# A change to a kernel

A Trainium2 kernel in raw Bass. Each change is traced through the code before it is run; then its result is given, and at the end why.

## The inputs

From the reference program:

~~~python
kernel_name = 'mk_vit_tower_cls_d2_tok_img1024_r4_7c70e9'
~~~

The reference program's inputs, by name, type and shape:

~~~text
x: float32 [32, 3, 96, 96]
cls_tok: float32 [1, 1, 256]
L0_tok_W: float32 [256, 768]
L0_tok_b: float32 [256]
L0_tok_cls_token: float32 [1, 1, 256]
L0_tok_pos_embed: float32 [1, 37, 256]
L0_attn_Wq: float32 [256, 256]
L0_attn_Wk: float32 [256, 256]
L0_attn_Wv: float32 [256, 256]
L0_attn_Wo: float32 [256, 256]
L0_ffn_w_gate: float32 [8, 256]
L0_ffn_w_in: float32 [8, 1024, 256]
L0_ffn_w_out: float32 [8, 256, 1024]
L1_attn_Wq: float32 [256, 256]
L1_attn_bq: float32 [256]
L1_attn_Wk: float32 [256, 256]
L1_attn_bk: float32 [256]
L1_attn_Wv: float32 [128, 256]
L1_attn_bv: float32 [128]
L1_attn_Wqv: float32 [512, 256]
L1_attn_bqv: float32 [512]
L1_attn_Ws: float32 [1, 48]
L1_attn_bs: float32 [1]
L1_attn_Wf: float32 [256, 256]
L1_attn_bf: float32 [256]
L1_attn_Wr1: float32 [512, 256]
L1_attn_br1: float32 [512]
L1_attn_Wr2: float32 [256, 512]
L1_attn_br2: float32 [256]
L1_attn_g1: float32 [256]
L1_attn_b1: float32 [256]
L1_attn_g2: float32 [256]
L1_attn_b2: float32 [256]
L1_ffn_W_fc: float32 [1024, 256]
L1_ffn_ln_w: float32 [1024]
L1_ffn_ln_b: float32 [1024]
L1_ffn_W_proj: float32 [256, 1024]
~~~

## The kernel

This version passes the check below. Parts that the changes do not touch are left out, as marked.

~~~python
from contextlib import ExitStack
import numpy as np
import concourse.bass as bass
from concourse import mybir
F32 = mybir.dt.float32
F32R = mybir.dt.float32r
BF16 = mybir.dt.bfloat16
ALU = mybir.AluOpType
ACT = mybir.ActivationFunctionType
AX = mybir.AxisListType.X
B, IMG, PATCH, CIN = 32, 96, 16, 3
D, H, HD, E, HID = 256, 16, 16, 8, 1024
S = (IMG // PATCH) ** 2 + 2
G = 3
R = G * S
T = -(-B // G)
LAST_SKIP = (G * T - B) * S
P = 128
NP = CIN * PATCH * PATCH // P
DC = D // P
HC = HID // P
RK = 8
QK = 32
HF = H // 2
VW = RK * HD
VE = VW + RK + 1
EPS = 1e-5
LOG_ZERO = -30000.0
# ... lines 29 to 35 stand in the diff
RW = BS + 1
A_P, A_QKV, A_O, A_END = np.cumsum([0, NP * D, DC * 3 * D, DC * D]).tolist()
W2 = VW + RK + H
C_QK, C_V, C_G, C_F, C_R1, C_R2, C_END = np.cumsum([0, DC * 2 * D, DC * W2, DC * E, DC * D, DC * 2 * D, 4 * D]).tolist()
CHUNK = C_END // E
PV_GROUPS = [(0, 3), (3, 3), (6, 3), (9, 3), (12, 2), (14, 2)]
GS = 12
MS = 11
def constants():
    c = np.zeros((P, CW), np.float32)
    c[:, CI:CI + P] = np.eye(P)
    p = np.arange(P)
    c[:, CH:CH + HF] = p[:, None] // HD == np.arange(HF)
    c[:, CB:CB + G] = np.where(p[:, None] // S == np.arange(G), 0.0, LOG_ZERO)
    c[:, CT:CT + E * E] = (np.arange(E)[None, :] < np.arange(E)[:, None]).astype(np.float32).ravel()
    inv = (np.float32(1.0) / np.float32(10000.0) ** (np.arange(0, HD, 2, dtype=np.float32) / np.float32(HD)))
    ang = (p % S).astype(np.float32)[:, None] * inv.astype(np.float32)[None, :]
# ... lines 53 to 59 stand in the diff
def since(eng, sem, value):
    if not isinstance(value, int) or value > 0:
        eng.wait_ge(sem, value)
def vit_tower(nc, x_tiles, consts, vectors, rows, w_a, w_c, wqv, w_in, w_out, fc, proj, lnw, out):
    with ExitStack() as ctx:
        def sb(name, shape, dt=F32):
            return ctx.enter_context(nc.sbuf_tensor(name, shape, dt))
        def sems(names):
            return [ctx.enter_context(nc.semaphore(n)) for n in names.split()]
        cst = sb("cst", [P, CW])
# ... lines 70 to 73 left out
        wa = sb("wa", [P, 2, A_END], F32R)
        wc = sb("wc", [P, 2, C_END], F32R)
        we_h = sb("we_h", [P, DC, E, D], F32R)
        we_l = sb("we_l", [P, DC, E, D], F32R)
        ebuf = sb("ebuf", [P, 2, HC * D])
# ... lines 79 to 82 left out
        k_exp = sb("k_exp", [P, 2, HF, R])
        q_exp = sb("q_exp", [P, 2, G, R + S])
        sc = sb("sc", [P, H, S])
# ... lines 86 to 94 left out
        x2 = sb("x2", [P, D])
        r2 = sb("r2", [P, D])
        x3 = sb("x3", [P, D])
# ... lines 98 to 100 left out
        cmask = sb("cmask", [P, HF * S], BF16)
        half = sb("half", [P, 1])
        ones = sb("ones", [P, P])
        small = sb("small", [P, 6 * 20])
        smax = sb("smax", [P, H])
        rinv0 = sb("rinv0", [P, H])
        gl = sb("gl", [P, 8, E])
        g8 = sb("g8", [P, 2, E, E])
        qvs = sb("qvs", [P, T, H])
        cb = sb("cb", [P, H])
        vtab = sb("vtab", [P, VW + RK])
# ... lines 112 to 118 stand in the diff
        qk_rows = raw[:, T * D:(T + 2) * D]
        r_rows = raw[:, (T + 2) * D:(T + 4) * D]
        ptf = pt[:].rearrange("p h r -> p (h r)")
        r32 = x_raw[:, 0:4 * R]
        y4 = x_raw[:, 4 * R:6 * R].rearrange("p (c r) -> p c r", c=DC)
        rh = xs[:, 0, 0:4 * R].rearrange("p (j r) -> p j r", j=4)
        rl = xs[:, 1, 0:4 * R].rearrange("p (j r) -> p j r", j=4)
# ... lines 126 to 136 stand in the diff
        score = ctx.enter_context(nc.psum_tensor("score", [P, 2, 512], F32))
        tb = [ctx.enter_context(nc.psum_tensor(f"tb{i}", [P, 512], F32)) for i in range(2)]
        bz = ctx.enter_context(nc.psum_tensor("bz", [P, 512], F32))
        bk2 = lambda i: score[:, i, :]
        cst_in, vec_in, row_in, wp_in, wqkv_in, wo_in, wc_in, wqv_in, x_in, expert_in, fc_in, lnw_in, stored = sems(
            "cst_in vec_in row_in wp_in wqkv_in wo_in wc_in wqv_in x_in expert_in fc_in lnw_in stored")
        init, table, wa_hi, wa_lo, wc_split, x_split, prep, prep_mm = sems(
            "init table wa_hi wa_lo wc_split x_split prep prep_mm")
        patch_mm, embedded, qkv_mm, roped_parts, roped, v0_ready, qkT_mm = sems(
            "patch_mm embedded qkv_mm roped_parts roped v0_ready qkT_mm")
        q_ready, k_ready, s_mm, s_max, shifted, exps, pt_mm, pt_even, pt_odd = sems(
            "q_ready k_ready s_mm s_max shifted exps pt_mm pt_even pt_odd")
        pv0_mm, rinv0_ready, o_ready, wo_mm, res0 = sems("pv0_mm rinv0_ready o_ready wo_mm res0")
        combined, we_hi, we_lo = sems("combined we_hi we_lo")
        gate_mm, gate_step, gate_exp, moe_mm, moe_scaled, moe_acc = sems(
            "gate_mm gate_step gate_exp moe_mm moe_scaled moe_acc")
        qk1_mm, v1_mm, qk1_out, qkT1_mm, v1_ready, v1_moved, pv1_mm, pv1_out, mix_step, mix_exp, x1_kept = sems(
# ... lines 154 to 161 stand in the diff
            return dict(stat=stat, rstd=rstd, normed=normed, at=small[:, at * 20:(at + 1) * 20])
        def turn_place(name):
            mm, hi, lo = sems(f"{name}_mm {name}_hi {name}_lo")
            return dict(mm=mm, hi=hi, lo=lo)
        nA, n1, n2, n3, n4 = (norm_place(f"norm{i}", i) for i in range(5))
        nD = norm_place("normD", 5)
        tA, tO, t1, t2, t3, t4, tD = (turn_place(n) for n in ("xT", "oT", "c1T", "c2T", "attT", "c3T", "dT"))
        aff2, aff4 = sems("aff2 aff4")
        dve_passed, gp_passed = sems("dve_passed gp_passed")
        block = ctx.enter_context(nc.Block())
        @block.sync
        def _(sp):
            sp.dma_start(x_raw[:], x_tiles[0]).then_inc(x_in, 16)
            sp.dma_start(raw[:, A_P:A_QKV], w_a[:, A_P:A_QKV]).then_inc(wp_in, 16)
            sp.dma_start(row[:], rows).then_inc(row_in, 16)
            sp.dma_start(cst[:], consts).then_inc(cst_in, 16)
            sp.dma_start(raw[:, A_QKV:A_O], w_a[:, A_QKV:A_O]).then_inc(wqkv_in, 16)
            sp.dma_start(raw[:, A_O:A_END], w_a[:, A_O:A_END]).then_inc(wo_in, 16)
            sp.dma_start(vec[:], vectors).then_inc(vec_in, 16)
            sp.dma_start(ptf[:, 0:4 * D], wqv).then_inc(wqv_in, 16)
            def load_expert(e):
                sp.dma_start(ebuf[:, 0, :], w_in[e]).then_inc(expert_in, 16)
                sp.dma_start(ebuf[:, 1, :], w_out[e]).then_inc(expert_in, 16)
            def load_x(t):
                sp.wait_ge(x_split, 2 * t)
                sp.dma_start(x_raw[:], x_tiles[t]).then_inc(x_in, 16)
            load_expert(0)
            sp.wait_ge(wa_hi, 3)
            sp.wait_ge(wa_lo, 3)
            sp.dma_start(raw[:], w_c).then_inc(wc_in, 16)
            load_x(1)
            with sp.Fori(1, E) as t:
                load_x(t + 1)
                sp.wait_ge(combined, t)
                load_expert(t)
            load_x(E + 1)
            load_x(E + 2)
# ... lines 199 to 206 stand in the diff
            sp.wait_ge(done, T)
            sp.dma_start(out[B * S - (R - LAST_SKIP):B * S, :], h[LAST_SKIP:R, T - 1, :]).then_inc(stored, 16)
            sp.wait_ge(stored, 16 * T)
        @block.gpsimd
        def _(gp):
            gp.memset(half[:], -0.5).then_inc(init, 1)
            gp.memset(ones[:], 1.0).then_inc(init, 1)
            gp.memset(q_exp[:], 0.0).then_inc(init, 1)
            gp.memset(v0[:], 1.0).then_inc(init, 1)
            gp.memset(v1[:], 1.0).then_inc(init, 1)
            def split_x(t):
# ... lines 218 to 222 left out
                gp.tensor_tensor(xs[:, 1, :], x_raw[:], xs[:, 0, :].bitcast(F32), ALU.subtract).then_inc(x_split, 1)
            def rstd(n, t, sem=None):
                gp.wait_ge(n["stat"], 3 * t + 3)
                gp.tensor_tensor(n["at"][0:R, 9:10], n["at"][0:R, 8:9], half[0:R], ALU.pow).then_inc(n["rstd"], 1)
            def a_step(t, split=True):
# ... lines 228 to 232 left out
                gp.tensor_tensor(rq[0:R], rc[0:R], rs[0:R], ALU.add).then_inc(roped, 1)
# ... lines 234 to 237 left out
            def a_step_wc(t):
# ... lines 239 to 242 left out
                gp.tensor_tensor(wc[:, 1, part], raw[:, part], wc[:, 0, part].bitcast(F32), ALU.subtract).then_inc(wc_split, 1)
# ... lines 244 to 248 left out
            def c1_add(t, experts):
                for e in experts:
# ... lines 251 to 255 left out
                    gp.tensor_tensor(h[0:R, t, :], h[0:R, t, :], scaled[0:R, e % 4, :], ALU.add).then_inc(moe_acc, 1)
            def c2_keep(t):
                gp.wait_ge(n2["normed"], t + 1)
                stand(gp, gp_passed)
                gp.tensor_tensor(x1b[0:R, t, :], x1[0:R], row[0:R, BF:BF + D], ALU.add).then_inc(x1_kept, 1)
            def c3_h(t):
                gp.wait_ge(n4["normed"], t + 1)
                gp.tensor_tensor(r2[0:R], r2[0:R], row[0:R, BR2:BR2 + D], ALU.add).then_inc(h_r2, 1)
                gp.wait_ge(h_r2, 2 * t + 1)
                stand(gp, gp_passed)
                gp.tensor_tensor(h[0:R, t, :], h[0:R, t, :], r2[0:R], ALU.add).then_inc(h_r2, 1)
# ... lines 267 to 279 left out
                if on[4]:
                    c3_h(i - 4)
                if on[1]:
                    c1_add(i - 1, range(4, E))
            for i in range(5):
                c_step(i, 0, i)
            with gp.Fori(5, T) as i:
                c_step(i, 0, 4)
            for i in range(T, T + 4):
                c_step(i, i - T + 1, 4)
# ... lines 290 to 296 stand in the diff
            gp.wait_ge(bw_ready, 1)
            def d_step(i, first, last):
                on = [first <= k <= last for k in range(3)]
                if on[0]:
                    rstd(nD, i)
                if on[1]:
                    d2(i - 1)
            for i in range(3):
                d_step(i, 0, i)
            with gp.Fori(3, T) as i:
# ... lines 307 to 309 left out
        def _(act):
            for i, (a, b, s) in enumerate(((A_P, A_QKV, wp_in), (A_QKV, A_O, wqkv_in), (A_O, A_END, wo_in))):
                act.wait_ge(s, 16)
                act.activation(wa[:, 0, a:b], raw[:, a:b], ACT.Copy).then_inc(wa_hi, 1)
            def turn_hi(tp, xh, src, t, free=None):
# ... lines 315 to 317 left out
                act.activation(xh[:], src, ACT.Copy).then_inc(tp["hi"], 1)
            def two(x):
                return x.rearrange("p (c r) -> p c r", c=DC)
            def affine_hi(tp, aff, y, xh, src, g, b, t, free):
                act.wait_ge(tp["mm"], t + 1)
                since(act, tp["lo"], t)
                for c in range(DC):
                    act.activation(y[:, c, :], src[:, c, :], ACT.Identity, bias=vec[:, b + c:b + c + 1],
                                   scale=vec[:, g + c:g + c + 1]).then_inc(aff, 1)
                act.wait_ge(aff, 2 * t + 2)
                since(act, *free)
                act.activation(xh[:], y[:], ACT.Copy).then_inc(tp["hi"], 1)
            def a1_x(t):
                turn_hi(tA, xth[0], two(bk[0][:, 256:256 + 2 * R]), t, (qkv_mm, t))
            def a1_v(t):
                act.wait_ge(qkv_mm, t + 1)
                since(act, pv0_mm, t)
                act.activation(v0[0:R, :, 0:HD], bk[2][0:R, 0:D].rearrange("p (h d) -> p h d", h=H),
                               ACT.Copy).then_inc(v0_ready, 1)
            def a1_q(t):
                act.wait_ge(qkT_mm, t + 1)
                since(act, s_mm, t)
                for f in range(2):
                    act.activation(qd(f),
                                   bk[2][:, f * R:(f + 1) * R].rearrange("p (b s) -> p b s", b=G),
                                   ACT.Copy).then_inc(q_ready, 1)
            def qd(f):
                return q_exp[:, f, :, 0:S]
            def softmax_exp(n):
                act.wait_ge(shifted, 2 * n + 2)
                since(act, pt_mm, 4 * n)
                for b in range(G):
                    act.activation(p_exp[0:R, :, b * S:(b + 1) * S], sc[0:R], ACT.Exp,
                                   bias=cst[0:R, CB + b:CB + b + 1], scale=SCALE).then_inc(exps, 1)
            def pt_out(n, free, groups):
                for g in groups:
# ... lines 354 to 356 left out
                    act.activation(pt[0:R, 4 * g:4 * g + 4, :], tb[g % 2][0:R, 0:4 * R].rearrange("p (h r) -> p h r", h=4),
                                   ACT.Copy).then_inc(pt_odd if g % 2 else pt_even, 1)
            def a2_o(t):
                turn_hi(tO, xth[1], two(bk2(1)[:, 0:2 * R]), t, (wo_mm, t))
            def expert_hi(e):
                act.wait_ge(combined, e + 1)
                act.activation(we_h[:, :, e, :], bz[:].rearrange("p (m n) -> p m n", m=DC), ACT.Copy).then_inc(we_hi, 1)
# ... lines 364 to 391 left out
            def c2_x(t):
                affine_hi(t2, aff2, y2, xth[1], two(tb[0][:, 0:2 * R]), G1, B1, t, (v1_mm, t))
            def c2_rows(t):
                act.wait_ge(qk1_mm, t + 1)
                since(act, qkT1_mm, t)
                act.activation(qk_rows[0:R], tb[1][0:R, :], ACT.Copy).then_inc(qk1_out, 1)
            def c3_rows(t):
                act.wait_ge(wr1_mm, t + 1)
                since(act, r1T_mm, t)
                act.activation(r_rows[0:R], bz[0:R, :], ACT.Copy).then_inc(wr1_out, 1)
            def c2_q(t):
                act.wait_ge(qkT1_mm, t + 1)
                for f in range(2):
                    act.activation(qd(f), tb[0][:, f * R:(f + 1) * R].rearrange("p (b s) -> p b s", b=G),
# ... lines 406 to 411 left out
            def c2_pv(t, groups):
                for g in groups:
# ... lines 414 to 417 left out
                    act.activation(o1[0:R, h0:h0 + k, :],
                                   score[0:R, g % 2, 0:k * VE].rearrange("p (h d) -> p h d", h=k), ACT.Copy).then_inc(pv1_out, 1)
# ... lines 420 to 422 left out
            def c3_att(t):
                turn_hi(t3, xth[2], two(bz[:, 0:2 * R]), t, (wr1_mm, t))
            def c3_x(t):
                affine_hi(t4, aff4, y4, xth[2], two(bz[:, 0:2 * R]), G2, B2, t, (wf_mm, t + 1))
            def c3_relu(t):
                act.wait_ge(r1T_mm, t + 1)
                since(act, relu_lo, t)
                for j in range(4):
                    act.activation(r32[:, j * R:(j + 1) * R], bz[:, j * R:(j + 1) * R], ACT.Relu,
                                   bias=vec[:, BR1 + j:BR1 + j + 1]).then_inc(relu_32, 1)
            def c1_scale(t, pairs):
                for p in pairs:
                    act.wait_ge(moe_mm, 4 * t + p + 1)
                    act.wait_ge(gate_step, GS * t + GS)
                    for e in (2 * p, 2 * p + 1):
                        since(act, moe_acc, E * t + e - 3)
                        act.activation(scaled[0:R, e % 4, :], bk[1 + p % 2][0:R, (e % 2) * D:(e % 2 + 1) * D], ACT.Copy,
                                       scale=gl[0:R, 7, e:e + 1]).then_inc(moe_scaled, 1)
# ... lines 441 to 471 left out
                if on[2]:
                    softmax_exp(i - 2 + T)
                if on[1]:
                    c1_scale(i - 1, (3,))
                if on[0]:
                    c1_x(i)
            for i in range(5):
                c_step(i, 0, i)
            with act.Fori(5, T) as i:
# ... lines 481 to 493 stand in the diff
                    act.wait_ge(gT_mm, 2 * t + q + 1)
                    if q == 0:
                        since(act, proj_mm, t)
                    act.activation(gth[:, 4 * q:4 * q + 4, :], score[:, q, 0:4 * R].rearrange("p (c r) -> p c r", c=4),
                                   ACT.Copy).then_inc(gT_hi, 1)
            def d_step(i, first, last):
                on = [first <= k <= last for k in range(3)]
                if on[2]:
                    d2_hi(i - 2)
# ... lines 503 to 513 left out
        def _(dve):
            V = nc.vector
            def moments(*places):
# ... lines 517 to 523 left out
                for n, src, dst, t, free in places:
                    dve.wait_ge(n["stat"], 3 * t + 2)
                    V.tensor_scalar(n["at"][0:R, 8:9], n["at"][0:R, 7:8], EPS, None, ALU.add).then_inc(n["stat"], 1)
            def normed(*places):
                for n, src, dst, t, free in places:
                    dve.wait_ge(n["rstd"], t + 1)
                    since(dve, *free)
                    V.tensor_scalar(dst, src, n["at"][0:R, 6:7], n["at"][0:R, 9:10], ALU.subtract, ALU.mult).then_inc(n["normed"], 1)
# ... lines 532 to 536 left out
            def turn_lo(tp, xh, xl, src, t):
                dve.wait_ge(tp["hi"], t + 1)
                V.tensor_tensor(xl[:], src, xh[:].bitcast(F32), ALU.subtract).then_inc(tp["lo"], 1)
            def affine_lo(tp, y, xh, xl, t):
                dve.wait_ge(tp["hi"], t + 1)
                V.tensor_tensor(xl[:], y[:], xh[:].bitcast(F32), ALU.subtract).then_inc(tp["lo"], 1)
            dve.wait_ge(init, 5)
            dve.wait_ge(row_in, 16)
            V.tensor_tensor(row[0:R, TOK:TOK + D], row[0:R, TOK:TOK + D], row[0:R, POS:POS + D], ALU.add).then_inc(table, 1)
            for i, (a, b) in enumerate(((A_P, A_QKV), (A_QKV, A_O), (A_O, A_END))):
                dve.wait_ge(wa_hi, i + 1)
# ... lines 548 to 554 stand in the diff
                dve.wait_ge(embedded, t + 1)
                norms((nA, h[0:R, t, :], xn[0:R], t, (tA["mm"], t)))
            def a1_x(t):
                turn_lo(tA, xth[0], xtl[0], two(bk[0][:, 256:256 + 2 * R]), t)
            def a1_rope(t):
                dve.wait_ge(qkv_mm, t + 1)
                since(dve, roped, t)
                qk = bk[1][0:R, :].rearrange("p (h d) -> p h d", d=HD)
                cos = cst[0:R, CC:CC + HD].unsqueeze(1).broadcast_to([R, 2 * H, HD])
                V.tensor_tensor(rc[0:R].rearrange("p (h d) -> p h d", d=HD), qk, cos, ALU.mult).then_inc(roped_parts, 1)
                for i in range(2):
                    a, b = i * HD // 2, (1 - i) * HD // 2
                    sin = cst[0:R, CS + a:CS + a + HD // 2].unsqueeze(1).broadcast_to([R, 2 * H, HD // 2])
                    V.tensor_tensor(rs[0:R].rearrange("p (h d) -> p h d", d=HD)[:, :, a:a + HD // 2],
                                    qk[:, :, b:b + HD // 2], sin, ALU.mult).then_inc(roped_parts, 1)
            def a1_k(t):
                dve.wait_ge(qkT_mm, t + 1)
                since(dve, s_mm, t)
                for f in range(2):
                    kT = bk[1][:, f * R:(1 + f) * R].unsqueeze(1).broadcast_to([P, HF, R])
                    V.tensor_tensor(k_exp[:, f], kT, hmask, ALU.mult).then_inc(k_ready, 1)
            def softmax_shift(n):
                dve.wait_ge(s_mm, n + 1)
                s = score[0:R, :, 0:HF * S].rearrange("p f (h j) -> p f h j", j=S)
# ... lines 579 to 581 left out
                for f in range(2):
                    V.tensor_tensor(sc[0:R, f * HF:(f + 1) * HF, :], s[:, f],
                                    smax[0:R, f * HF:(f + 1) * HF].unsqueeze(2).broadcast_to([R, HF, S]),
                                    ALU.subtract).then_inc(shifted, 1)
            def pt_out(n, free):
                for g in (1, 3):
# ... lines 588 to 590 left out
                    V.tensor_copy(pt[0:R, 4 * g:4 * g + 4, :],
                                  tb[1][0:R, 0:4 * R].rearrange("p (h r) -> p h r", h=4)).then_inc(pt_odd, 1)
            def a2_o(t):
                dve.wait_ge(pv0_mm, t + 1)
                o = score[0:R, 0, 0:H * (HD + 1)].rearrange("p (h d) -> p h d", h=H)
# ... lines 596 to 598 left out
                V.tensor_tensor(att[0:R].rearrange("p (h d) -> p h d", h=H), o[:, :, 0:HD],
                                rinv0[0:R].unsqueeze(2).broadcast_to([R, H, HD]), ALU.mult).then_inc(o_ready, 1)
            def a2_lo(t):
                turn_lo(tO, xth[1], xtl[1], two(bk2(1)[:, 0:2 * R]), t)
            def a2_res(t):
                dve.wait_ge(wo_mm, t + 1)
                V.tensor_tensor(h[0:R, t, :], bk2(1)[0:R, 256:512], h[0:R, t, :], ALU.add).then_inc(res0, 1)
            def expert_lo(e):
                dve.wait_ge(we_hi, e + 1)
                V.tensor_tensor(we_l[:, :, e, :], bz[:].rearrange("p (m n) -> p m n", m=DC),
                                we_h[:, :, e, :].bitcast(F32), ALU.subtract).then_inc(we_lo, 1)
# ... lines 610 to 618 left out
            for c in range(DC):
                V.tensor_tensor(tmp[:, c * VW:(c + 1) * VW].rearrange("p (r d) -> p r d", r=RK),
                                wv[:, c, 0:VW].rearrange("p (r d) -> p r d", r=RK), wso.broadcast_to([P, RK, HD]),
                                ALU.mult).then_inc(table, 1)
            V.tensor_tensor(tmp[:, 2 * VW:3 * VW].rearrange("p (r d) -> p r d", r=RK),
                            row[:, BV:BV + VW].rearrange("p (r d) -> p r d", r=RK), wso.broadcast_to([P, RK, HD]),
                            ALU.mult).then_inc(table, 1)
            dve.wait_ge(table, 6)
            V.tensor_reduce(wv[:, :, VW:VW + RK], tmp[:, 0:2 * VW].rearrange("p (c r d) -> p c r d", c=DC, r=RK),
                            AX, ALU.add).then_inc(prep, 1)
            V.tensor_reduce(vtab[:, VW:VW + RK], tmp[:, 2 * VW:3 * VW].rearrange("p (r d) -> p r d", r=RK),
                            AX, ALU.add).then_inc(prep, 1)
            V.tensor_copy(vtab[:, 0:VW], row[:, BV:BV + VW]).then_inc(prep, 1)
            bl = tmp[:, 3 * VW:3 * VW + 4]
            V.tensor_scalar(bl, cst[:, CK:CK + 4], vec[:, WSQ:WSQ + 1], float(QK) ** -0.5, ALU.mult, ALU.mult).then_inc(table, 1)
            dve.wait_ge(table, 7)
            for c in range(4):
                V.tensor_scalar(tmp[:, 3 * VW + 4 + 4 * c:3 * VW + 8 + 4 * c], bl, vec[:, BQV + c:BQV + c + 1], None,
                                ALU.mult).then_inc(table, 1)
            dve.wait_ge(prep_mm, 1)
            V.tensor_copy(wv[:, :, VW + RK:W2], bz[:, 0:2 * H].rearrange("p (c h) -> p c h", c=DC)).then_inc(prep, 1)
            V.tensor_scalar(cb[:], bz[:, 2 * H:3 * H], row[:, BS:BS + 1], None, ALU.add).then_inc(prep, 1)
# ... lines 641 to 668 left out
            def place3(t):
                dve.wait_ge(n2["normed"], t + 1)
                return n3, x1[0:R], x2[0:R], t, (t2["mm"], t)
            def place4(t):
# ... lines 673 to 675 left out
                V.tensor_tensor(r2[0:R], bz[0:R, 256:512], x1b[0:R, t, :], ALU.add).then_inc(r2_ready, 1)
                dve.wait_ge(r2_ready, t + 1)
                return n4, r2[0:R], x3[0:R], t, (t4["mm"], t)
            def c1_x(t):
                turn_lo(t1, xth[0], xtl[0], two(bk[0][:, 0:2 * R]), t)
            def c2_v_move(t):
                dve.wait_ge(v1_ready, 2 * t + 2)
                since(dve, pv1_mm, 6 * t)
                V.tensor_copy(v1[0:R, 0:VE - 1], v1_next[0:R]).then_inc(v1_moved, 1)
            def gate(t, k):
# ... lines 686 to 688 left out
                before = cst[0:R, CT:CT + E * E].rearrange("p (a b) -> p a b", a=E)
# ... lines 690 to 698 left out
                elif k == 2:
                    ins = V.tensor_scalar(g[:, 2, :], g[:, 0, :], g[:, 1, 0:1], None, ALU.subtract)
# ... lines 701 to 704 left out
                elif k == 5:
                    ins = V.tensor_tensor(g8[0:R, 1], g8[0:R, 1], before, ALU.mult)
                elif k == 6:
                    ins = V.tensor_tensor(g8[0:R, 0], g8[0:R, 0], g8[0:R, 1], ALU.add)
                elif k == 7:
                    ins = V.tensor_reduce(g[:, 4, :], g8[0:R, 0], AX, ALU.add)
                elif k == 8:
                    dve.wait_ge(gate_exp, t + 1)
                    ins = V.scalar_tensor_tensor(g[:, 5, :], g[:, 4, :], 1.5, g[:, 3, :], ALU.is_lt, ALU.mult)
                elif k == 9:
                    ins = V.tensor_reduce(g[:, 6, 0:1], g[:, 5, :], AX, ALU.add)
                elif k == 10:
                    ins = V.reciprocal(g[:, 6, 1:2], g[:, 6, 0:1])
                else:
                    ins = V.tensor_scalar(g[:, 7, :], g[:, 5, :], g[:, 6, 1:2], None, ALU.mult)
# ... lines 720 to 722 left out
            def c2_k(t, halves):
                dve.wait_ge(qkT1_mm, t + 1)
                for f in halves:
                    kT = tb[1][:, f * R:(1 + f) * R].unsqueeze(1).broadcast_to([P, HF, R])
                    V.scalar_tensor_tensor(k_exp[:, f], kT, vec[:, BK + f:BK + f + 1], hmask,
                                           ALU.add, ALU.mult).then_inc(k_ready, 1)
            def c2_v(t):
                dve.wait_ge(v1_mm, t + 1)
                since(dve, v1_moved, t)
                V.tensor_tensor(v1_next[0:R], tb[0][0:R, 2 * R:2 * R + VE - 1], vtab[0:R], ALU.add).then_inc(v1_ready, 1)
                V.tensor_tensor(qvs[0:R, t, :], tb[0][0:R, 2 * R + VE - 1:2 * R + W2], cb[0:R], ALU.add).then_inc(v1_ready, 1)
            def mix(t, k):
# ... lines 735 to 740 left out
                rden, top, rsum = (mr[0:R, i] for i in range(3))
# ... lines 742 to 747 left out
                elif k == 1:
                    ins = V.tensor_tensor(c, o1[0:R, :, VW:VW + RK], over(rden), ALU.mult)
                elif k == 2:
                    dve.wait_ge(v1_ready, 2 * t + 2)
                    ins = V.tensor_tensor(c, c, over(qvs[0:R, t, :]), ALU.add)
                elif k == 3:
                    ins = V.tensor_reduce(top, c, AX, ALU.max)
                elif k == 4:
                    ins = V.tensor_tensor(c, c, over(top), ALU.subtract)
                elif k == 5:
                    dve.wait_ge(mix_exp, t + 1)
                    ins = V.tensor_reduce(top, ex, AX, ALU.add)
                elif k == 6:
                    ins = V.reciprocal(rsum, top)
                elif k == 7:
                    ins = V.tensor_tensor(rsum, rsum, rden, ALU.mult)
                elif k == 8:
                    ins = V.tensor_tensor(w, ex, over(rsum), ALU.mult)
                elif k == 9:
                    ins = V.tensor_tensor(o, o, w.unsqueeze(3).broadcast_to([R, H, RK, HD]), ALU.mult)
                else:
# ... lines 769 to 771 left out
                    ins = V.tensor_reduce(att[0:R].rearrange("p (h d) -> p h d", h=H), o.rearrange("p h r d -> p h d r"),
                                          AX, ALU.add)
                ins.then_inc(mix_step, 1)
            def c3_att(t):
                turn_lo(t3, xth[2], xtl[2], two(bz[:, 0:2 * R]), t)
            def c3_x(t):
                affine_lo(t4, y4, xth[2], xtl[2], t)
            def c3_relu(t):
# ... lines 780 to 783 left out
                V.tensor_tensor(rl[:], r32.rearrange("p (j r) -> p j r", j=4), rh[:].bitcast(F32), ALU.subtract).then_inc(relu_lo, 1)
            def c3_res(t):
                dve.wait_ge(wr2_mm, t + 1)
                dve.wait_ge(h_r2, 2 * t + 2)
                V.tensor_tensor(h[0:R, t, :], bz[0:R, 0:D], h[0:R, t, :], ALU.add).then_inc(res1, 1)
# ... lines 789 to 836 left out
            for i in range(2):
                V.tensor_reduce(th[:, i:i + 1], ebuf[:, i, :], AX, ALU.add, apply_absolute_value=True).then_inc(tern, 1)
            dve.wait_ge(tern_mm, 1)
            V.tensor_scalar(th[:, 2:4], tb[0][:, 0:2], 0.5 / (D * HID), 0.5e-6, ALU.mult, ALU.add).then_inc(tern, 1)
            dve.wait_ge(tern, 3)
            V.tensor_scalar(th[:, 4:6], th[:, 2:4], -1.0, None, ALU.mult).then_inc(tern, 1)
            dve.wait_ge(tern, 4)
            dve.wait_ge(wo_mm, T)
            for i in range(2):
                V.tensor_scalar(wa[:, i, 0:HC * D], ebuf[:, i, :], th[:, 4 + i:5 + i], None, ALU.is_lt).then_inc(tern, 1)
            dve.wait_ge(tern, 6)
            for i in range(2):
                V.scalar_tensor_tensor(wa[:, i, 0:HC * D], ebuf[:, i, :], th[:, 2 + i:3 + i],
                                       wa[:, i, 0:HC * D].bitcast(F32), ALU.is_gt, ALU.subtract).then_inc(tern, 1)
# ... lines 851 to 857 left out
                dve.wait_ge(res1, t + 1)
                norms((nD, h[0:R, t, :], xn[0:R], t, (tD["mm"], t) if not isinstance(t, int) or t else (t1["mm"], T)))
            def d1_x(t):
                turn_lo(tD, xth[0], xtl[0], two(bk[0][:, 0:2 * R]), t)
            def d2_norm(t):
                st = mx[0:R, 0, 0:12]
                for q in range(2):
                    dve.wait_ge(gelu, 2 * t + q + 1)
                    V.bn_stats(st[:, 6 * q:6 * q + 6], gel[0:R, q * 512:(q + 1) * 512]).then_inc(g_stat, 1)
                dve.wait_ge(g_stat, 4 * t + 2)
# ... lines 868 to 876 stand in the diff
                    V.tensor_tensor(gtl[:, 4 * q:4 * q + 4, :], score[:, q, 0:4 * R].rearrange("p (c r) -> p c r", c=4),
# ... lines 878 to 892 stand in the diff
                    d2_lo(i - 2)
                if on[0]:
                    d1_norm(i)
                if on[1]:
                    d2_norm(i - 1)
                if on[2]:
                    d2_out(i - 2)
                if on[0]:
                    d1_x(i)
            for i in range(3):
# ... lines 903 to 908 left out
        def _(pe):
            def mm3(dst, lh, ll, rh_, rl_, first, last):
                pe.matmul(dst, lh, rh_, start=first, stop=False)
                pe.matmul(dst, lh, rl_, start=False, stop=False)
                return pe.matmul(dst, ll, rh_, start=False, stop=last)
            def product(dst, xh, xl, w, at, width, cols):
                a, b = cols
                for c in range(DC):
                    o = at + c * width
                    last = mm3(dst, xh[:, c, :], xl[:, c, :], w[:, 0, o + a:o + b], w[:, 1, o + a:o + b], c == 0, c == DC - 1)
                return last
            def turned(dst, x):
                for c in range(DC):
                    last = pe.transpose(dst[:, c * R:(c + 1) * R], x[0:R, c * P:(c + 1) * P], cst[0:R, CI:CI + R])
# ... lines 923 to 926 left out
            def a1_patch(t):
                pe.wait_ge(x_split, 2 * t + 2)
                since(pe, tA["lo"], t)
                for c in range(NP):
                    last = mm3(bk[0][0:R, 0:D], xs[:, 0, c * R:(c + 1) * R], xs[:, 1, c * R:(c + 1) * R],
                               wa[:, 0, A_P + c * D:A_P + (c + 1) * D], wa[:, 1, A_P + c * D:A_P + (c + 1) * D],
# ... lines 933 to 936 left out
            def a1_qkv(t):
# ... lines 938 to 940 left out
                product(bk[1][0:R, :], xth[0], xtl[0], wa, A_QKV, 3 * D, (0, 2 * D))
                product(bk[2][0:R, 0:D], xth[0], xtl[0], wa, A_QKV, 3 * D, (2 * D, 3 * D)).then_inc(qkv_mm, 1)
# ... lines 943 to 947 left out
            def scores(n, causal):
                pe.wait_ge(q_ready, 2 * n + 2)
                pe.wait_ge(k_ready, 2 * n + 2)
                for f in range(2):
                    dst = score[0:R, f, 0:HF * S]
                    if causal:
                        pe.matmul(dst, idb[0:R, 0:R], cmask[0:R], start=True, stop=False)
                    for b in range(G):
                        last = pe.matmul(dst, q_exp[:, f].rearrange("p b x -> p (b x)")[:, b * R:(b + 1) * R],
                                         k_exp[:, f, :, b * S:(b + 1) * S], start=(not causal and b == 0), stop=(b == G - 1))
                last.then_inc(s_mm, 1)
            def turn_p(n):
                pe.wait_ge(exps, 3 * n + 3)
                for g in range(4):
# ... lines 962 to 965 left out
                    for i in range(4):
                        last = pe.transpose(tb[g % 2][0:R, i * R:(i + 1) * R], p_exp[0:R, 4 * g + i, :], cst[0:R, CI:CI + R])
                    last.then_inc(pt_mm, 1)
            def a2_pv(t):
# ... lines 970 to 972 left out
                for i in range(H):
                    last = pe.matmul(score[0:R, 0, i * (HD + 1):(i + 1) * (HD + 1)], pt[0:R, i, :], v0[0:R, i, :],
# ... lines 975 to 978 left out
            def a2_wo(t):
                pe.wait_ge(tO["lo"], t + 1)
                product(bk2(1)[0:R, 256:512], xth[1], xtl[1], wa, A_O, D, (0, D)).then_inc(wo_mm, 1)
            def combine(e, m):
# ... lines 983 to 985 left out
                for c in range(HC):
                    last = pe.matmul(bz[:, m * D:(m + 1) * D], ebuf[:, 0, c * D + m * P:c * D + (m + 1) * P],
                                     ebuf[:, 1, c * D:(c + 1) * D], start=(c == 0), stop=(c == HC - 1))
# ... lines 989 to 992 left out
            pe.wait_ge(table, 3)
# ... lines 994 to 999 left out
            pe.wait_ge(table, 11)
            tmp = p_exp[:].rearrange("p h r -> p (h r)")
            for c in range(4):
                for m in range(DC):
                    pe.matmul(bz[:, m * H + 4 * c:m * H + 4 * c + 4], ptf[:, c * D + m * P:c * D + (m + 1) * P],
                              tmp[:, 3 * VW:3 * VW + 4], start=True, stop=True)
                last = pe.matmul(bz[:, 2 * H + 4 * c:2 * H + 4 * c + 4], ones[:],
# ... lines 1007 to 1038 left out
            def c1_moe(t, pairs):
                for p in pairs:
                    since(pe, moe_scaled, E * t + 2 * (p - 1))
                    for c in range(DC):
                        last = mm3(bk[1 + p % 2][0:R, :], xth[0][:, c, :], xtl[0][:, c, :],
                                   we_h[:, c, 2 * p:2 * p + 2, :].rearrange("p e d -> p (e d)"),
                                   we_l[:, c, 2 * p:2 * p + 2, :].rearrange("p e d -> p (e d)"), c == 0, c == DC - 1)
                    last.then_inc(moe_mm, 1)
            def c2_x(t):
                since(pe, pt_even, 2 * (t + T))
                since(pe, pt_odd, 2 * (t + T))
                turn(t2, tb[0][:, 0:2 * R], x2, n3["normed"], t)
            def c2_qkv(t):
                pe.wait_ge(t2["lo"], t + 1)
                product(tb[1][0:R, :], xth[1], xtl[1], wc, C_QK, 2 * D, (0, 2 * D)).then_inc(qk1_mm, 1)
                product(tb[0][0:R, 2 * R:2 * R + W2], xth[1], xtl[1], wc, C_V, W2, (0, W2)).then_inc(v1_mm, 1)
            def c2_qkT(t):
                pe.wait_ge(qk1_out, t + 1)
                pe.wait_ge(v1_ready, 2 * t + 2)
                turned(tb[0][:, 0:2 * R], qk_rows[:, 0:D])
                turned(tb[1][:, 0:2 * R], qk_rows[:, D:2 * D]).then_inc(qkT1_mm, 1)
            def c2_pv(t, groups):
# ... lines 1061 to 1063 left out
                for g in groups:
# ... lines 1065 to 1067 left out
                    for i in range(k):
                        last = pe.matmul(score[0:R, g % 2, i * VE:(i + 1) * VE], pt[0:R, h0 + i, :], v1[0:R, :],
                                         start=True, stop=True)
                    last.then_inc(pv1_mm, 1)
            def c3_att(t):
                since(pe, res1, t)
                pe.wait_ge(mix_step, MS * t + MS)
                turned(bz[:, 0:2 * R], att).then_inc(t3["mm"], 1)
            def c3_wf(t):
                pe.wait_ge(t3["lo"], t + 1)
                product(bz[0:R, 256:512], xth[2], xtl[2], wc, C_F, D, (0, D)).then_inc(wf_mm, 1)
            def c3_x(t):
                turn(t4, bz[:, 0:2 * R], x3, n4["normed"], t)
            def c3_r1(t):
                pe.wait_ge(t4["lo"], t + 1)
                product(bz[0:R, :], xth[2], xtl[2], wc, C_R1, 2 * D, (0, 2 * D)).then_inc(wr1_mm, 1)
            def c3_r1T(t):
                pe.wait_ge(wr1_out, t + 1)
                turned(bz[:, 0:2 * R], r_rows[:, 0:D])
                turned(bz[:, 2 * R:4 * R], r_rows[:, D:2 * D]).then_inc(r1T_mm, 1)
            def c3_r2(t):
                pe.wait_ge(relu_lo, t + 1)
                for j in range(4):
                    o = C_R2 + j * D
                    last = mm3(bz[0:R, 0:D], rh[:, j, :], rl[:, j, :], wc[:, 0, o:o + D], wc[:, 1, o:o + D], j == 0, j == 3)
# ... lines 1093 to 1137 left out
            pe.wait_ge(tern, 2)
            pe.wait_ge(pt_even, 2 * T)
            pe.matmul(tb[0][:, 0:2], ones[:], th[:, 0:2], start=True, stop=True).then_inc(tern_mm, 1)
            pe.wait_ge(tern, 3)
            for i in range(1, 5):
                c_step(i, 0, i)
            with pe.Fori(5, T) as i:
                c_step(i, 0, 4)
            for i in range(T, T + 4):
                c_step(i, i - T + 1, 4)
            pe.wait_ge(tern, 9)
# ... lines 1149 to 1154 stand in the diff
                pe.wait_ge(tD["lo"], t + 1)
                since(pe, gelu, 2 * t)
                for q in range(2):
                    for c in range(DC):
                        w = fct[:, c, q * 512:(q + 1) * 512]
                        pe.matmul(bk[1 + q][0:R, :], xth[0][:, c, :], w, start=(c == 0), stop=False)
# ... lines 1161 to 1179 stand in the diff
                if on[2]:
                    d2_turn(i - 2)
                if on[1]:
                    d1_fc(i - 1)
                if on[2]:
                    d2_proj(i - 2)
                if on[0]:
                    d1_x(i)
            for i in range(3):
                d_step(i, 0, i)
# ... lines 1190 to 1193 left out
def lay_out(i):
    f = np.float32
    a = {k: np.asarray(v) for k, v in i.items()}
# ... lines 1197 to 1202 left out
    xt = np.zeros((T, P, NP, G, S), f)
# ... lines 1204 to 1206 left out
    rows = np.zeros((P, RW), f)
    tok = np.concatenate([a["cls_tok"].reshape(1, D), a["L0_tok_cls_token"].reshape(1, D),
                          np.broadcast_to(a["L0_tok_b"], (S - 2, D))], 0)
    pos = np.concatenate([np.zeros((1, D), f), a["L0_tok_pos_embed"].reshape(S - 1, D)], 0)
    rows[:R, TOK:TOK + D] = np.tile(tok, (G, 1))
    rows[:R, POS:POS + D] = np.tile(pos, (G, 1))
# ... lines 1213 to 1215 left out
    vectors = np.concatenate(
        [column(a["L1_attn_g1"], 2), column(a["L1_attn_b1"], 2), column(a["L1_attn_g2"], 2), column(a["L1_attn_b2"], 2),
         column(a["L1_attn_bq"], 2), column(a["L1_attn_bk"], 2), column(a["L1_attn_br1"], 4), column(a["L1_ffn_ln_b"], HC),
         column(a["L1_attn_bqv"], 4), np.tile(ws[:QK], 4)[:, None]], 1)
    w_a = np.concatenate(
        [chunks(a["L0_tok_W"].T, NP), chunks(np.concatenate([a["L0_attn_Wq"].T, a["L0_attn_Wk"].T, a["L0_attn_Wv"].T], 1), DC),
         chunks(a["L0_attn_Wo"].T, DC)], 1)
    wv = np.concatenate([a["L1_attn_Wv"].T, np.zeros((D, W2 - VW), f)], 1)
    w_c = np.concatenate(
        [chunks(np.concatenate([a["L1_attn_Wq"].T, a["L1_attn_Wk"].T], 1), DC), chunks(wv, DC), chunks(a["L0_ffn_w_gate"].T, DC),
         chunks(a["L1_attn_Wf"].T, DC), chunks(a["L1_attn_Wr1"].T, DC), chunks(a["L1_attn_Wr2"].T, 4)], 1)
    return {
        "x_tiles": xt.reshape(T, P, NP * R), "consts": constants(), "vectors": vectors, "rows": rows,
        "w_a": w_a, "w_c": w_c, "wqv": chunks(a["L1_attn_Wqv"], 4),
        "w_in": a["L0_ffn_w_in"].reshape(E, P, HC * D), "w_out": a["L0_ffn_w_out"].transpose(0, 2, 1).reshape(E, P, HC * D),
        "fc": chunks(a["L1_ffn_W_fc"].T, DC), "proj": chunks(a["L1_ffn_W_proj"].T, HC),
        "lnw": np.broadcast_to(a["L1_ffn_ln_w"], (R, HID)),
    }
def kernel(**inputs):
# ... lines 1235 to 1237 left out
    arrays = {f"in_{k}": np.ascontiguousarray(v) for k, v in lay_out(inputs).items()}
    args = [nc.dram_tensor(k, v.shape, mybir.dt.from_np(v.dtype), kind="ExternalInput").ap() for k, v in arrays.items()]
    out = nc.dram_tensor("out_0", (B * S, D), F32, kind="ExternalOutput").ap()
    vit_tower(nc, *args, out)
    r = run(nc, [arrays], core_ids=[0])
    return r.results[0]["out_0"].reshape(B, S, D)
~~~

## The check

Each version is built for the chip and then run in the instruction-level simulator with its race detector on. The run must end, and the outputs must be finite and agree with the reference within bounds. A version can fail by a data race, a semaphore race, a deadlock, NaN or inf, wrong values, a read of memory that it has not written, or a refusal by the build. The simulator fills memory that was never written with NaN and refuses most reads of bytes that still belong to an earlier tile. The race detector takes semaphore waits and drains, with what follows from them, as order. Queue order serves between TensorE's matmuls and transposes, except in the row-tile case below; on another engine it does not order a compute instruction's write after an earlier compute instruction's read, whatever the distance. It also counts as data races, when nothing orders them, two engines on one PSUM bank and 32-partition quadrant, reads included; two matmuls from different row tiles of one tiling mode into one bank and quadrant; and two Pool instructions in which different Q7 cores both read or both write the same 16 partitions, the cores being counted from each operand's start partition. A wait on an engine's compute instruction covers its earlier compute instructions. Most reads of SBUF or PSUM bytes last written under another tensor's name are refused, padding included.

## Change 1, to the kernel above

~~~diff
--- before.py
+++ after.py
@@ -29,7 +29,8 @@
 MASKED = -1e30
 SCALE = HD ** -0.5
 CI, CH, CB, CT, CC, CS, CK, CM = np.cumsum([0, P, HF, G, E * E, HD, HD, 4]).tolist()
-CW = CM + HF * S
+CE = CM + HF * S
+CW = CE + 2
 G1, B1, G2, B2, BQ, BK, BR1, LNB, BQV, WSQ = np.cumsum([0, 2, 2, 2, 2, 2, 2, 4, HC, 4]).tolist()
 VC = WSQ + 1
 TOK, POS, BV, BF, BR2, WSO, BS = np.cumsum([0, D, D, VW, D, D, HD]).tolist()
@@ -53,7 +54,8 @@
     c[:, CC:CC + HD] = np.concatenate([np.cos(ang), np.cos(ang)], 1)
     c[:, CS:CS + HD] = np.concatenate([-np.sin(ang), np.sin(ang)], 1)
     c[:, CK:CK + 4] = p[:, None] // QK == np.arange(4)
-    c[:, CM:] = np.tile(np.where(np.arange(S)[None, :] > (p % S)[:, None], MASKED, 0.0), (1, HF))
+    c[:, CE:CW] = (0.0, EPS)
+    c[:, CM:CE] = np.tile(np.where(np.arange(S)[None, :] > (p % S)[:, None], MASKED, 0.0), (1, HF))
     return c
 def stand(eng, passed):
     eng.sem_inc(passed, 1)
@@ -112,7 +114,7 @@
         mx = sb("mx", [P, 3, H * RK])
         mr = sb("mr", [P, 3, H])
         th = sb("th", [P, 6])
-        grs = sb("grs", [P, T, 2])
+        lnw_r = sb("lnw_r", [P, HC], F32R)
         o1f = o1[:].rearrange("p h d -> p (h d)")
         rc, rs, rq = (o1f[:, i * 2 * D:(i + 1) * 2 * D] for i in range(3))
         x1b = raw[:, 0:T * D].rearrange("p (t d) -> p t d", t=T)
@@ -126,11 +128,16 @@
         fct = wa[:, 0, 0:DC * HID].rearrange("p (c n) -> p c n", c=DC)
         projt = wa[:, 1, 0:HC * D].rearrange("p (c n) -> p c n", c=HC)
         gel = ebuf[:, 0, 0:HID]
-        gw = ebuf[:, 1, 0:HID]
-        bw = ebuf[:, 0, HID:HID + D]
+        lnwc, lnwc_l = (vtab[:, i * HC:(i + 1) * HC] for i in range(2))
+        lnwc_h = lnw_r[:]
+        pw_h = ([wa[:, 0, HC * D + c * D:HC * D + (c + 1) * D] for c in range(6)]
+                + [wa[:, 1, HC * D + c * D:HC * D + (c + 1) * D] for c in range(2)])
+        pw_l = we_h[:, 1].rearrange("p e d -> p (e d)").rearrange("p (c n) -> p c n", c=HC)
+        bw = x2
+        ncs = x3
         gth = we_h[:, 0].rearrange("p e d -> p (e d)")[:, 0:HC * R].rearrange("p (c r) -> p c r", c=HC)
-        gtl = we_h[:, 1].rearrange("p e d -> p (e d)")[:, 0:HC * R].rearrange("p (c r) -> p c r", c=HC)
-        lnwt = k_exp[:].rearrange("p f h r -> p (f h r)")[:, 0:HID]
+        gtl = we_h[:, 0].rearrange("p e d -> p (e d)")[:, HC * R:2 * HC * R].rearrange("p (c r) -> p c r", c=HC)
+        gst = qvs
         ident = cst[:, CI:CI + P]
         hmask = cst[:, CH:CH + HF].unsqueeze(2).broadcast_to([P, HF, R])
         bk = [ctx.enter_context(nc.psum_tensor(f"bank{i}", [P, 512], F32)) for i in range(3)]
@@ -154,8 +161,8 @@
             "qk1_mm v1_mm qk1_out qkT1_mm v1_ready v1_moved pv1_mm pv1_out mix_step mix_exp x1_kept")
         wf_mm, r2_ready, h_r2, wr1_mm, wr1_out, r1T_mm, relu_hi, relu_32, relu_lo, wr2_mm, res1 = sems(
             "wf_mm r2_ready h_r2 wr1_mm wr1_out r1T_mm relu_hi relu_32 relu_lo wr2_mm res1")
-        tern, tern_mm, fc_mm, gelu, g_stat, g_rstd, gw_ready, gT_mm, gT_hi, gT_lo, bw_ready = sems(
-            "tern tern_mm fc_mm gelu g_stat g_rstd gw_ready gT_mm gT_hi gT_lo bw_ready")
+        tern, tern_mm, fc_mm, gelu, g_stat, g_rstd, gT_mm, gT_hi, gT_lo, bw_ready, lnw_split, pw_ready, centred = sems(
+            "tern tern_mm fc_mm gelu g_stat g_rstd gT_mm gT_hi gT_lo bw_ready lnw_split pw_ready centred")
         proj_mm, hb_ready, done = sems("proj_mm hb_ready done")
         def norm_place(name, at):
             stat, rstd, normed = sems(f"{name}_stat {name}_rstd {name}_normed")
@@ -199,8 +206,8 @@
             sp.wait_ge(combined, E)
             sp.dma_start(ebuf[:, 0, :], fc).then_inc(fc_in, 16)
             sp.dma_start(ebuf[:, 1, :], proj).then_inc(fc_in, 16)
-            sp.wait_ge(s_mm, 2 * T)
-            sp.dma_start(lnwt[0:R], lnw).then_inc(lnw_in, 16)
+            sp.wait_ge(v1_ready, 2 * T)
+            sp.dma_start(lnwc, lnw[0:1, :].rearrange("o (c p) -> p (o c)", p=P), allow_slow_non_contiguous=True).then_inc(lnw_in, 16)
             with sp.Fori(0, T - 1) as t:
                 sp.wait_ge(done, t + 1)
                 sp.dma_start(out[bass.ds(t * R, R), :], h[0:R, t, :]).then_inc(stored, 16)
@@ -290,7 +297,7 @@
             def d2(t):
                 gp.wait_ge(g_stat, 4 * t + 4)
                 stand(gp, gp_passed)
-                gp.tensor_tensor(grs[0:R, t, 1:2], grs[0:R, t, 0:1], half[0:R], ALU.pow).then_inc(g_rstd, 1)
+                gp.tensor_tensor(gst[0:R, t, 2:3], gst[0:R, t, 1:2], half[0:R], ALU.pow).then_inc(g_rstd, 1)
                 gp.wait_ge(nD["normed"], t + 1)
                 stand(gp, gp_passed)
                 gp.tensor_tensor(h[0:R, t, :], h[0:R, t, :], bw[0:R], ALU.add).then_inc(hb_ready, 1)
@@ -481,13 +488,20 @@
                 c_step(i, 0, 4)
             for i in range(T, T + 4):
                 c_step(i, i - T + 1, 4)
+            act.wait_ge(lnw_in, 16)
+            act.activation(lnwc_h, lnwc, ACT.Copy).then_inc(lnw_split, 1)
+            act.wait_ge(lnw_split, 2)
+            for c in range(HC):
+                act.activation(pw_h[c], projt[:, c, :].bitcast(F32), ACT.Copy, scale=lnwc_h[:, c:c + 1].bitcast(F32)).then_inc(pw_ready, 1)
+                act.activation(pw_l[:, c, :], projt[:, c, :].bitcast(F32), ACT.Copy, scale=lnwc_l[:, c:c + 1]).then_inc(pw_ready, 1)
             def d1(t):
                 turn_hi(tD, xth[0], two(bk[0][:, 0:2 * R]), t, (fc_mm, 2 * t))
             def d1_gelu(t):
                 for q in range(2):
                     act.wait_ge(fc_mm, 2 * t + q + 1)
                     if q == 0:
-                        since(act, gw_ready, t)
+                        since(act, gT_mm, 2 * t)
+                        since(act, g_stat, 4 * t)
                     act.activation(gel[0:R, q * 512:(q + 1) * 512], bk[1 + q][0:R, :], ACT.Gelu).then_inc(gelu, 1)
             def d2_hi(t):
                 for q in range(2):
@@ -548,7 +562,7 @@
                 V.tensor_tensor(wa[:, 1, a:b], raw[:, a:b], wa[:, 0, a:b].bitcast(F32), ALU.subtract).then_inc(wa_lo, 1)
             dve.wait_ge(cst_in, 16)
             V.tensor_copy(idb[:], ident).then_inc(table, 1)
-            V.tensor_copy(cmask[:], cst[:, CM:CW]).then_inc(table, 1)
+            V.tensor_copy(cmask[:], cst[:, CM:CE]).then_inc(table, 1)
             def a1_embed(t):
                 dve.wait_ge(patch_mm, t + 1)
                 V.tensor_tensor(h[0:R, t, :], bk[0][0:R, 0:D], row[0:R, TOK:TOK + D], ALU.add).then_inc(embedded, 1)
@@ -868,9 +882,7 @@
                 stand(dve, dve_passed)
                 V.bn_aggr(mr[0:R, 0, 0:2], st).then_inc(g_stat, 1)
                 dve.wait_ge(g_stat, 4 * t + 3)
-                V.tensor_scalar(grs[0:R, t, 0:1], mr[0:R, 0, 1:2], EPS, None, ALU.add).then_inc(g_stat, 1)
-                since(dve, gT_mm, 2 * t)
-                V.scalar_tensor_tensor(gw[0:R], gel[0:R], mr[0:R, 0, 0:1], lnwt[0:R], ALU.subtract, ALU.mult).then_inc(gw_ready, 1)
+                V.tensor_tensor(gst[0:R, t, 0:2], mr[0:R, 0, 0:2], cst[0:R, CE:CE + 2], ALU.add).then_inc(g_stat, 1)
             def d2_lo(t):
                 for q in range(2):
                     dve.wait_ge(gT_hi, 2 * t + q + 1)
@@ -878,15 +890,21 @@
                                     gth[:, 4 * q:4 * q + 4, :].bitcast(F32), ALU.subtract).then_inc(gT_lo, 1)
             def d2_out(t):
                 dve.wait_ge(proj_mm, t + 1)
+                V.scalar_tensor_tensor(r2[0:R], ncs[0:R], gst[0:R, t, 0:1], tb[0][0:R, 0:D], ALU.mult, ALU.add).then_inc(centred, 1)
+                dve.wait_ge(centred, t + 1)
                 dve.wait_ge(hb_ready, t + 1)
                 dve.wait_ge(g_rstd, t + 1)
-                V.scalar_tensor_tensor(h[0:R, t, :], tb[0][0:R, 0:D], grs[0:R, t, 1:2], h[0:R, t, :],
+                V.scalar_tensor_tensor(h[0:R, t, :], r2[0:R], gst[0:R, t, 2:3], h[0:R, t, :],
                                        ALU.mult, ALU.add).then_inc(done, 1)
+            dve.wait_ge(lnw_split, 1)
+            V.tensor_tensor(lnwc_l, lnwc, lnwc_h.bitcast(F32), ALU.subtract).then_inc(lnw_split, 1)
             dve.wait_ge(pv1_mm, 6 * T)
             V.tensor_copy(pt[:, 0:HC, :], vec[:, LNB:LNB + HC].unsqueeze(2).broadcast_to([P, HC, R])).then_inc(tern, 1)
             dve.wait_ge(tern_mm, 2)
             V.tensor_copy(bw[0:R], tb[1][0:R, 0:D]).then_inc(bw_ready, 1)
-            dve.wait_ge(lnw_in, 16)
+            dve.wait_ge(tern_mm, 3)
+            V.tensor_scalar(ncs[0:R], tb[1][0:R, D:2 * D], -1.0, None, ALU.mult).then_inc(bw_ready, 1)
+            dve.wait_ge(bw_ready, 2)
             def d_step(i, first, last):
                 on = [first <= k <= last for k in range(3)]
                 if on[2]:
@@ -1149,6 +1167,11 @@
             for c in range(HC):
                 last = pe.matmul(tb[1][0:R, 0:D], pt[:, c, :], projt[:, c, :].bitcast(F32), start=(c == 0), stop=(c == HC - 1))
             last.then_inc(tern_mm, 1)
+            pe.wait_ge(pw_ready, 2 * HC)
+            for c in range(HC):
+                pe.matmul(tb[1][0:R, D:2 * D], ones[:, 0:R], pw_h[c].bitcast(F32), start=(c == 0), stop=False)
+                last = pe.matmul(tb[1][0:R, D:2 * D], ones[:, 0:R], pw_l[:, c, :].bitcast(F32), start=False, stop=(c == HC - 1))
+            last.then_inc(tern_mm, 1)
             def d1_x(t):
                 turn(tD, bk[0][:, 0:2 * R], xn, nD["normed"], t)
             def d1_fc(t):
@@ -1161,19 +1184,18 @@
                         last = pe.matmul(bk[1 + q][0:R, :], xtl[0][:, c, :], w, start=False, stop=(c == DC - 1))
                     last.then_inc(fc_mm, 1)
             def d2_turn(t):
-                pe.wait_ge(gw_ready, t + 1)
+                pe.wait_ge(gelu, 2 * t + 2)
                 since(pe, gT_lo, 2 * t)
                 for q in range(2):
                     for c in range(4):
                         k = 4 * q + c
-                        last = pe.transpose(score[:, q, c * R:(c + 1) * R], gw[0:R, k * P:(k + 1) * P], cst[0:R, CI:CI + R])
+                        last = pe.transpose(score[:, q, c * R:(c + 1) * R], gel[0:R, k * P:(k + 1) * P], cst[0:R, CI:CI + R])
                     last.then_inc(gT_mm, 1)
             def d2_proj(t):
                 pe.wait_ge(gT_lo, 2 * t + 2)
                 since(pe, done, t)
                 for c in range(HC):
-                    pe.matmul(tb[0][0:R, 0:D], gth[:, c, :], projt[:, c, :], start=(c == 0), stop=False)
-                    last = pe.matmul(tb[0][0:R, 0:D], gtl[:, c, :], projt[:, c, :], start=False, stop=(c == HC - 1))
+                    last = mm3(tb[0][0:R, 0:D], gth[:, c, :], gtl[:, c, :], pw_h[c], pw_l[:, c, :], c == 0, c == HC - 1)
                 last.then_inc(proj_mm, 1)
             def d_step(i, first, last):
                 on = [first <= k <= last for k in range(3)]
~~~

### Trace

1. The diff, hunk by hunk.
   - Constants: `CE = CM + HF * S`, `CW = CE + 2`. `cst` gains two columns holding (0.0, EPS), and the mask moves to `CM:CE`.
   - Tensors: `grs` goes; `lnw_r` [128, 8] F32R arrives.
   - Views: `gw` and `lnwt` go. `lnwc`/`lnwc_l` lie in `vtab`, `pw_h` in the tail of `wa`, `pw_l` in `we_h[:, 1]`, `bw` in `x2`, `ncs` in `x3`, `gtl` in `we_h[:, 0]`, `gst` in `qvs`.
   - Semaphores: `gw_ready` goes; `lnw_split`, `pw_ready`, `centred` arrive.
   - SP: the `lnw` load waits on `v1_ready` and lands transposed in `lnwc`.
   - Pool: the pow uses `gst`.
   - ACT: `lnwc_h`, then 16 products into `pw_h`/`pw_l`; `d1_gelu` has new waits.
   - DVE: `cmask` slice, `gst` sum, `centred` step, `lnwc_l`, and `ncs` from `tb[1]`.
   - PE: 16 column-sum matmuls into `tb[1][0:R, D:2 * D]`; `d2_turn` reads `gel`; `d2_proj` uses `mm3`.

2. Sizes: R=114, T=11, D=256, HC=8, HF*S=304. A_END = 1536+1536+512 = 3584. `pw_h` covers `wa[:, 0, 2048:3584]` for c=0..5 and `wa[:, 1, 2048:2560]` for c=6,7. `fct` and `projt` each end at 2048, so nothing overlaps. `gth` takes 0:912 and `gtl` 912:1824 of 2048. `pw_l` takes all 2048 of `we_h[:, 1]`. All fit. The `cmask` source `CM:CE` is again 304 wide, matching its tile.

3. Does the `lnw` load overwrite `vtab` too early? `c2_v` reads `vtab` in the instruction with the first of two `v1_ready` increments per t. SP waits for `2 * T` = 22, the last one. The view `lnw[0:1, :].rearrange("o (c p) -> p (o c)", p=P)` gives [128, 8] with element (p, c) = lnw[128c+p]. This agrees with `projt` row c*128+p. The o stride of 1024 equals 8*128, so (o c) merges. It makes 1024 four-byte runs over 16 engines, far below the descriptor limit of the Trainium skill's DMA page. Closed.

4. Split of `lnwc`: ACT waits `lnw_in` 16 and writes `lnw_r` (count 1). DVE waits 1 and writes `lnwc_l` (count 2). ACT waits 2. The chain has no cycle: DVE's `lnwc_l` comes after its last `c_step`, as ACT's does after its own. DVE's read of `lnwc` follows the DMA through ACT's wait. Closed.

5. Are the sources and targets of the products free? `projt` is written by DVE's ternary steps, earlier in DVE's stream than the `lnw_split` increment to 2, so ACT's wait covers them. The `wa` tail held QKV and Wo weights. DVE waited `wo_mm` T before the ternary writes, and that passes on to ACT. `we_h[:, 1]` was last read by PE's `c1_moe`, and ACT's `c1_scale` waited `moe_mm` up to 4*10+3+1=44. DVE's `expert_lo` reads are covered by `lnw_split`. The outputs are F32R, written as F32R by ACT, and the scale is a [128,1] fp32 pointer. Closed.

6. Column sums on PE. The stream is:
   - `last = pe.matmul(tb[1][0:R, 0:D], pt[:, c, :], ...)`, `last.then_inc(tern_mm, 1)`, giving `tern_mm` = 2;
   - `pe.wait_ge(pw_ready, 2 * HC)`;
   - `pe.matmul(tb[1][0:R, D:2 * D], ones[:, 0:R], pw_h[c].bitcast(F32), start=(c == 0), ...)`, then `tern_mm` = 3.

   `tb[1]` is [128, 512] F32, 2 KiB per partition, exactly one bank. The second group's `start` clears only written-bits. The Trainium skill's PSUM page says the data stay, and the first group is already complete. So the `bw` values are not lost by that.

7. DVE beside it: `dve.wait_ge(tern_mm, 2)`, `V.tensor_copy(bw[0:R], tb[1][0:R, 0:D]).then_inc(bw_ready, 1)`, `dve.wait_ge(tern_mm, 3)`, then the `ncs` read. Is the `bw` copy ordered before PE's column-sum writes into the same bank, partitions 0-113? PE's only wait between its groups is `pw_ready` 16. That comes from ACT, whose last outside wait is `lnw_split` 2. DVE raises `lnw_split` to 2 before the `pt` copy, hence before the `bw` copy. No path leads from `bw_ready` to PE: Pool alone waits for 1, and DVE itself for 2.

8. The other direction: DVE waits `tern_mm` 2 and copies. PE can then have `pw_ready` at 16 already, because ACT does not depend on `tern_mm`, and can start writing columns 256-511 while DVE reads columns 0-255. The columns are disjoint, but the Trainium skill's PSUM page states that two engines on one bank and quadrant collide whatever the address, and that guarding must be by bank. The check counts the pair as a data race. Every line between the two groups on PE is printed, so no unseen wait can close it. This stays open and is a finding.

9. `d2_norm` and `gst`: `g_stat` gets 2 from `bn_stats`, 1 from `bn_aggr`, 1 from the sum, so 4 per t. Pool waits `4 * t + 4`. For t=1, the wait `4 * t + 2` = 6 before `bn_aggr` covers t=0's read of `mr` at count 4. `gst` columns 0:3 lie within the 16 of `qvs`. Closed.

10. `gel` reuse: `d1_gelu(t)` waits `gT_mm` 2t (PE's transposes of t-1) and `g_stat` 4t (DVE's statistics of t-1). `d2_turn(t)` waits `gelu` 2t+2. At step i=5, ACT's gelu for t=4 needs `gT_mm` 8, from PE's `d2_turn(3)`, which PE issues first in that step and which needs `gelu` 8 from step 4. There is no cycle. The first gelu over `ebuf` follows DVE's ternary reads through `lnw_split`. Closed.

11. `d2_out`: the `r2` write for t+1 follows `proj_mm` t+2, whose PE group waited `done` t+1, so the earlier `r2` read is finished. `tb[0]` is the only PSUM input. The formula (gel·pw − mean·colsum)·rstd + h is the same layer norm, and `bw` is still added by Pool. PE's reads of `x2` and `x3` precede `tern_mm` 2 in its stream. Values are right.

12. Weighing: everything checked closes except the `bw` copy against the column-sum matmuls in `tb[1]`. No semaphore orders the pair on any schedule. The 16 ACT products may separate the two in time, but elapsed time is not order for the detector. A data race on that PSUM bank is forecast.

Verdict before the run: it fails with a data race (chance of passing: 6 in 100).

### Result

The version failed with a data race.

~~~text
PsumBankConflict: PSUM bank conflict (core 0): DVE READ(tb1) and the earlier PE WRITE(tb1) both use PSUM bank 6, partitions 0-31, and nothing orders them: the earlier instruction is PE instruction #2403 and engine DVE is only synchronized with PE instructions through #2393.
Prior Instruction I-4610 :  PE Matmult out=[dt.float32@tb1_set+256:[[512, 114], [1, 256]]] in=[dt.float32@we_h_set+3072:[[4096, 128], [1, 256]], dt.float32@ones_set:[[128, 128], [1, 114]]] start_tensor_calc=False stop_tensor_calc=False tile_size=(128, 128) tile_position=(0, 0) 
Current Instruction I-2775 : DVE TensorCopy wait:S[tern_mm]>=2 out=[dt.float32@x2_set:[[256, 114], [1, 256]]] in=[dt.float32@tb1_set:[[512, 114], [1, 256]]]  update:S[bw_ready]++1
~~~

## Trying a fix

Step 7, with step 8, already found this. PE #2403 is a column-sum matmul writing `tb1_set+256`; DVE I-2775 is the `bw` copy, which waits only for `tern_mm` 2 and so covers PE through #2393. PE needs a wait on `bw_ready` 1 before that group.

~~~diff
--- before.py
+++ after.py
@@ -1169,4 +1169,5 @@
             last.then_inc(tern_mm, 1)
             pe.wait_ge(pw_ready, 2 * HC)
+            pe.wait_ge(bw_ready, 1)
             for c in range(HC):
                 pe.matmul(tb[1][0:R, D:2 * D], ones[:, 0:R], pw_h[c].bitcast(F32), start=(c == 0), stop=False)
~~~

PE now starts the column sums only after the `bw` copy has read the bank. The copy needs `tern_mm` 2, which PE raises before the new wait, so no cycle arises. The `ncs` increment of `bw_ready` follows `tern_mm` 3, hence the wait. The `gst` read in `d2_out` is ordered through `gT_lo` and `proj_mm`. What remains is a fault in the later D phase, which the first message may have hidden. Chance of passing: 87 in 100.

The patched version passed the check.

The run confirms that `pe.wait_ge(bw_ready, 1)` orders the `bw` copy before the column sums in `tb[1]`, without a deadlock or a second fault; the patched version was not run on a chip. This cures the fault and adds no more order than one bank needs. It gives up any overlap of the copy with the column sums. The wait could equally stand before `pe.wait_ge(pw_ready, 2 * HC)`.

## Why change 1 failed

The check and the Trainium skill's PSUM page both guard PSUM by bank and quadrant, so disjoint columns do not help. The original kernel has the same copy, but there no printed PE write to `tb[1]` follows the bias group.

On a chip, if the two overlap, the Trainium skill's PSUM page says `PSUM_COLLISION` is raised and colliding reads mostly return wrong data, so `bw` could be harmed (not run).

The trace in hindsight. The forecast was right, and steps 7 and 8 decided it.

Step 7, "No path leads from `bw_ready` to PE", is too absolute: Pool's `gp.wait_ge(bw_ready, 1)` precedes `rstd(nD, i)`, which leads through DVE's `normed` to PE's `d1_x`. That is after the column sums, so the finding stands.

Step 8, "ACT does not depend on `tern_mm`", fails for count 1: DVE waits `tern_mm` 1 before raising `lnw_split` to 2. It holds for count 2, the one that matters.

The patched version keeps every other line of the change and passes, which supports the closures of steps 3 to 5 and 9 to 11.

To carry over. When a change adds a matmul group to unused columns of a PSUM bank, check that waits order the group against every other engine's read or write of that bank in the same 32-partition quadrants, whether that access comes before the group or after it. Disjoint columns do not replace such a wait.
